# A change to a kernel

A Trainium2 kernel in raw Bass. Each change is traced through the code before it is run; then its result is given, and at the end why.

## The inputs

From the reference program:

~~~python
kernel_name = 'mk_early_fusion_d1_tok_img1024_r4_94a5b7'
~~~

The reference program's inputs, by name, type and shape:

~~~text
x: float32 [64, 3, 96, 96]
txt: float32 [64, 77, 256]
L0_tok_W: float32 [256, 768]
L0_tok_b: float32 [256]
L0_tok_cls_token: float32 [1, 1, 256]
L0_tok_pos_enc: float32 [1, 37, 256]
L0_attn_Wq: float32 [256, 256]
L0_attn_bq: float32 [256]
L0_attn_Wk: float32 [256, 256]
L0_attn_bk: float32 [256]
L0_attn_Wv: float32 [256, 256]
L0_attn_bv: float32 [256]
L0_attn_Wo: float32 [256, 256]
L0_attn_bo: float32 [256]
L0_ffn_gate_w: float32 [8, 256]
L0_ffn_w_gate: float32 [8, 128, 256]
L0_ffn_w_up: float32 [8, 128, 256]
L0_ffn_w_down: float32 [8, 256, 128]
~~~

## The kernel

This version passes the check below. Parts that the changes do not touch are left out, as marked.

~~~python
from contextlib import ExitStack
import numpy as np
import concourse.bass as bass
from concourse import mybir
F32 = mybir.dt.float32
F32R = mybir.dt.float32r
BF16 = mybir.dt.bfloat16
I32 = mybir.dt.int32
U32 = mybir.dt.uint32
ALU = mybir.AluOpType
ACT = mybir.ActivationFunctionType
AX_X = mybir.AxisListType.X
P = 128
# ... lines 14 to 21 left out
KC = D // P
# ... lines 23 to 28 left out
EXPERTS = 8
INNER = 128
REGION = TOKENS + P
ROW = D + 4
# ... lines 33 to 39 left out
TILES = (TOKENS + EXPERTS * (P - 1)) // P
# ... lines 41 to 56 left out
KGW = D + EXPERTS
RANK_AT, EARLY_AT = KC * KVW, 320
DUO = 2
RESULT_RING = 8
DUOS = TILES // DUO
# ... lines 62 to 64 left out
class Turn:
    def __init__(self, m, c, unroll=4):
        self.m, self.c, self.unroll, self.fixed = m, c, unroll, isinstance(m, int)
        self.n = unroll * m + c
    def __add__(self, k):
        return Turn(self.m, self.c + k, self.unroll)
    def __sub__(self, k):
        return Turn(self.m, self.c - k, self.unroll)
    def had(self, back):
        return not self.fixed or self.n - back >= 0
    def within(self, count):
        return not self.fixed or 0 <= self.n < count
    def upto(self, back=0, per=1):
        return per * (self.n - back + 1)
    def slot(self, ring):
        return self.c % ring
    def rounds(self, ring, back=0):
        return self.m * (self.unroll // ring) + (self.c - back) // ring + 1
def build(nc, x, txt, w_tok, pos, wq, bq, wkgv, wo, wo_rows, bias, drop, bias_kv, bo_col, wgu_in, wdown_in, ids, consts, slots, out):
    scratch = nc.dram_tensor("sorted_rows", (EXPERTS * REGION + P, ROW), F32, kind="Internal").ap()
    with ExitStack() as ctx:
        def sb(name, shape, dt=F32, at=ctx):
            return at.enter_context(nc.sbuf_tensor(name, shape, dt))
        def parts(name, shape, at=ctx):
            return sb(name + "_hi", shape, F32R, at), sb(name + "_lo", shape, F32R, at)
        def ps(name, shape):
            return ctx.enter_context(nc.psum_tensor(name, shape, F32))
        def sem(name):
            return ctx.enter_context(nc.semaphore(name))
        rows_all = sb("rows_all", [P, TILES, ROW])
        wq_hi, wq_lo = parts("wq", [P, KC, D])
# ... lines 96 to 101 stand in the diff
        gate_c = sb("gate_c", [P, KC, EXPERTS])
        bias_bf = sb("bias_bf", [P, KGW], BF16)
        z_eps = sb("z_eps", [P, 1])
        one_neg = sb("one_neg", [P, 1])
        ones_bf = sb("ones_bf", [P, TOK], BF16)
        earlier = sb("earlier", [TOK, TOK], BF16)
        half_neg = sb("half_neg", [P, 2])
        silu_ahead = sb("silu_ahead", [P, 1])
        ids_s = sb("ids_s", [TOK, IMAGES], I32)
        tail_rows = sb("tail_rows", [P, ROW])
        con_s = sb("con_s", [P, CONST_W])
        con, at = {}, 0
        for name, (height, width) in CONSTS.items():
            con[name] = con_s[0:height, at:at + width]
# ... lines 116 to 129 left out
        xnT_hi, xnT_lo = parts("xnT", [P, 2, KC, QW])
# ... lines 131 to 144 left out
        with ExitStack() as room:
            xp_hi, xp_lo = parts("xp", [P, X_RING, FC, P], room)
# ... lines 147 to 149 left out
            w_tok_hi, w_tok_lo = parts("w_tok", [P, FC, D], room)
# ... lines 151 to 155 left out
        with ExitStack() as room:
# ... lines 157 to 167 left out
            attnT_hi, attnT_lo = parts("attnT", [P, KC, 2 * TOK], room)
            rows = sb("rows", [TOK, 4, 2, ROW], at=room)
            stats2 = sb("stats2", [TOK, 2, 6], at=room)
            mv2 = sb("mv2", [TOK, 4, 2, 2], at=room)
            ve2 = sb("ve2", [TOK, 2], at=room)
            rstd2 = sb("rstd2", [TOK, 4, 2], at=room)
            mean_neg = sb("mean_neg", [TOK, 4, 2], at=room)
            ratio = sb("ratio", [TOK, 2], at=room)
            logits = sb("logits", [TOK, 2, 2, EXPERTS], at=room)
            top = sb("top", [TOK, 2, 2], at=room)
            top_n = sb("top_n", [TOK, 2, 2], at=room)
            ranked = sb("ranked", [TOK, 2, EXPERTS], at=room)
            first = sb("first", [TOK, 2], at=room)
            chosen = sb("chosen", [TOK, 2, 2, EXPERTS], BF16, room)
            tanh_top = sb("tanh_top", [TOK, 2, 2], at=room)
            route_w = sb("route_w", [TOK, 2], at=room)
# ... lines 184 to 190 stand in the diff
            result = sb("result", [P, RESULT_RING, D], at=room)
        staging = rows_all[:, TILES // 2:, :].rearrange("p t w -> p (t w)")
        X_UNIT = FC * P
        sizes = [4 * X_UNIT, FC * D, KC * (KGW + D), KC * D, KC * KGW, KC * D]
        starts = [sum(sizes[:n]) for n in range(len(sizes) + 1)]
        assert starts[-1] <= staging.shape[1]
        x_in, w_tok_raw, wkgv_raw, wq_raw, wo_raw, wo_rows_s = (staging[:, a:b] for a, b in zip(starts, starts[1:]))
        wkgv_k, wq_k = wkgv_raw.rearrange("p (k w) -> p k w", k=KC), wq_raw.rearrange("p (k w) -> p k w", k=KC)
        wo_gate = wo_raw.rearrange("p (k w) -> p k w", k=KC)[:, :, D:]
        b_kg = ps("b_kg", [P, 2, 512])
        b_v = ps("b_v", [P, 512])
        b_att = ps("b_att", [P, 2, 512])
        b_w = ps("b_w", [P, 2, 512])
        b_t = ps("b_t", [P, 512])
        b_x, b_gu = (b_v[:, :], b_t[:, :]), (b_kg[:, 0, :], b_kg[:, 1, :])
        b_act, b_down = b_w[:, 0, 0:DUO * P], b_w[:, 1, 0:DUO * D]
# ... lines 207 to 212 left out
            return b_att[0:TOK, int(p == PAIRS - 3), RANK_AT:RANK_AT + 2 * EXPERTS]
        early_held, early_ends = b_att[0:EXPERTS, 0, EARLY_AT:EARLY_AT + 1], b_att[0:1, 0, EARLY_AT:EARLY_AT + ENDS_W]
        early_before = b_att[0:EXPERTS, 0, EARLY_AT + 32:EARLY_AT + 33]
        region_ends, region_end = b_att[0:1, 1, RANK_AT:RANK_AT + EXPERTS], b_att[0:EXPERTS, 1, EARLY_AT:EARLY_AT + 1]
        tile_ends = b_att[0:1, 1, EARLY_AT + 32:EARLY_AT + 32 + ENDS_W]
        def duo(ring, m, rounds=2):
            first = m.slot(rounds) * DUO
            return ring[:, first:first + DUO]
        def tiles_of(m):
            return [Turn(0, DUO * m.n + k) for k in range(DUO)]
        s_const = sem("s_const")
        s_tokw = sem("s_tokw")
        s_tokw2 = sem("s_tokw2")
# ... lines 226 to 232 stand in the diff
        pos_split = sem("pos_split")
        pos_done = sem("pos_done")
        posb_ready = sem("posb_ready")
        weight_hi = sem("weight_hi")
        s_posb = sem("s_posb")
        w_hi = sem("w_hi")
        w_lo = sem("w_lo")
        weight_step = sem("weight_step")
        x_loaded = [sem(f"x_loaded{k}") for k in range(4)]
        x_hi_ready = sem("x_hi_ready")
        x_lo_ready = sem("x_lo_ready")
        unit_done = sem("unit_done")
        patches_ready = sem("patches_ready")
# ... lines 246 to 286 left out
        top_n_ready = sem("top_n_ready")
        ranked_ready = sem("ranked_ready")
        first_ready = sem("first_ready")
        chosen_ready = sem("chosen_ready")
        so_far_ready = sem("so_far_ready")
        tanh_ready = sem("tanh_ready")
        rank_done = sem("rank_done")
        place_ready = sem("place_ready")
        field_step = sem("field_step")
        scattered = [sem(f"scattered{k}") for k in range(4)]
        table_pe = sem("table_pe")
        table_step = sem("table_step")
        table_ready = sem("table_ready")
        tail_zeroed = sem("tail_zeroed")
# ... lines 301 to 307 stand in the diff
        turn_a_done = sem("turn_a_done")
        actT_ready = sem("actT_ready")
        down_done = sem("down_done")
        result_ready = sem("result_ready")
        early_pe = sem("early_pe")
        early_chain = sem("early_chain")
        early_ready = sem("early_ready")
        stored = [sem(f"stored{k}") for k in range(RESULT_RING)]
        SMALL_DMAS, WEIGHT_DMAS = 1, 7
        CONST_DMAS = 3
        EXPERT_LOAD = 16
        GU_STEPS, DOWN_STEPS = (8, 9, 11, 12, 14, 15, 17, 18), (22, 24)
        def ahead(eng, value):
            return value if isinstance(value, int) else eng.to_reg(value)
# ... lines 322 to 324 left out
        def zero_tails(eng, experts):
# ... lines 326 to 328 left out
            for register in tail:
                at = eng.snap(register, min_val=0, max_val=EXPERTS * REGION - P)
                eng.dma_start(scratch[bass.ds(at, P), :], tail_rows[:]).then_inc(tail_zeroed, 16)
# ... lines 332 to 355 left out
        def _(sp):
            def load_unit(u):
                k = u.slot(4)
                if u.had(4):
                    sp.wait_ge(x_lo_ready, u.upto(4))
                sp.dma_start(x_in[:, k * X_UNIT:(k + 1) * X_UNIT], x[bass.ds(u.n, 1)]).then_inc(x_loaded[k], 16)
            def load_text(n):
                p = Turn(0, n)
                if p.had(2):
                    sp.wait_ge(mv1_ready, p.upto(2))
                sp.dma_start(rows_all[CLS_AT + 1:TOK, 2 * n:2 * n + 2, 0:D],
                             txt[:, 2 * n:2 * n + 2]).then_inc(s_in[p.slot(2)], 16)
            def patch_rows(k):
                for image, t, first, end in row_pieces(ROW_SETS[k]):
                    at = first - image * PATCHES
                    sp.wait_ge(patches_ready, t + 1)
                    sp.dma_start(rows_all[at:at + end - first, image, 0:D],
# ... lines 373 to 379 stand in the diff
                        sp.wait_ge(patch_in[k], 16 * len(row_pieces(ROW_SETS[k])))
                half = slice(n * EXPERTS // 2, (n + 1) * EXPERTS // 2)
                sp.dma_start(wdown[:, half], wdown_in.rearrange("p (e d) -> p e d", e=EXPERTS)[:, half]).then_inc(s_down_w, 16)
            def cls_rows(n):
                half = slice(n * IMAGES // 2, (n + 1) * IMAGES // 2)
                sp.dma_start(rows_all[CLS_AT:CLS_AT + 1, half, 0:D],
                             cls_row[:].rearrange("p (a d) -> p a d", a=1).to_broadcast([1, IMAGES // 2, D])
                             ).then_inc(s_cls_rows, 16)
            W_HALF = FC // 2 * D
            sp.dma_start(pos_s[:], pos).then_inc(s_pos, 16)
            sp.dma_start(w_tok_raw[:, 0:W_HALF], w_tok[:, 0:W_HALF]).then_inc(s_tokw, 16)
            load_unit(Turn(0, 0))
            sp.dma_start(w_tok_raw[:, W_HALF:], w_tok[:, W_HALF:]).then_inc(s_tokw2, 16)
            load_unit(Turn(0, 1))
# ... lines 394 to 439 left out
            for n in range(6, PAIRS):
                if n < len(ROW_SETS):
                    patch_rows(n)
                if n in GU_STEPS:
                    load_expert(GU_STEPS.index(n))
                if n in DOWN_STEPS:
                    load_down(DOWN_STEPS.index(n))
                load_text(n)
            start = [sp.alloc_register(f"start{k}") for k in range(4)]
            def load_tile(t):
                k, m = t.slot(4), t.n // DUO
                if t.n % DUO == 0 and m >= 4:
                    sp.wait_ge(row_loaded[m % 4], 16 * DUO * (m // 4))
# ... lines 453 to 455 left out
                sp.dma_start(rows_all[:, t.n, :], scratch[bass.ds(at, P), :]).then_inc(row_loaded[m % 4], 16)
# ... lines 457 to 475 left out
        def _(pool):
# ... lines 477 to 492 left out
            def rstd2_of(p):
# ... lines 494 to 506 left out
                G.tensor_copy(rows[:, k, :, MEAN], mv2[:, k, :, 0]).then_inc(rstd2_step, 1)
# ... lines 508 to 522 left out
            def scatter(p):
# ... lines 524 to 527 left out
                G.tensor_copy(rows[:, k, :, ID].bitcast(I32), ids_s[:, 2 * p:2 * p + 2]).then_inc(field_step, 1)
                pool.wait_ge(field_step, 4 * p + 1)
                G.tensor_tensor(rows[:, k, :, GAIN], route_w[:], rstd2[:, k, :], ALU.mult).then_inc(field_step, 1)
# ... lines 531 to 533 left out
                for b in range(2):
                    G.indirect_dma_start(
                        out=scratch[0:EXPERTS * REGION, :],
                        out_offset=bass.IndirectOffsetOnAxis(ap=place[:, k, b:b + 1], axis=0),
                        in_=rows[:, k, b, :], in_offset=None).then_inc(scattered[k], 16)
# ... lines 539 to 596 left out
            def duo_step(j):
                if (j - 1).within(DUOS):
                    m = j - 1
                    pool.wait_ge(result_ready, m.upto())
                    for t in tiles_of(m):
                        k = t.slot(RESULT_RING)
                        G.indirect_dma_start(
                            out=out, out_offset=bass.IndirectOffsetOnAxis(ap=rows_all[:, t.n, ID:ID + 1].bitcast(I32), axis=0),
                            in_=result[:, k, :], in_offset=None,
                            bounds_check=TOKENS - 1, oob_is_err=False).then_inc(stored[k], 16)
            straight(range(1, DUOS + 1), duo_step)
        @block.scalar
        def _(act):
            S = nc.scalar
            def unit(u):
                k = u.slot(4)
                act.wait_ge(x_loaded[k], 16 * u.rounds(4))
                if u.had(X_RING):
                    act.wait_ge(unit_done, u.upto(X_RING))
# ... lines 616 to 621 stand in the diff
                    act.wait_ge(wo_done, p)
                S.copy(attnT_hi[:], turned(turn_attn_bank(p))).then_inc(attnT_hi_ready, 1)
            def tanh(p):
                act.wait_ge(top_n_ready, p + 1)
                if p >= 2:
                    act.wait_ge(field_step, 4 * (p - 1))
                S.activation(tanh_top[:, p % 2, :], top_n[:, p % 2, :], ACT.Tanh, scale=0.5).then_inc(tanh_ready, 1)
            def centred(p):
                act.wait_ge(rstd2_step, 5 * p + 2)
                for b in range(2):
                    last = S.activation(rows[:, p % 4, b, 0:D], rows[:, p % 4, b, 0:D], ACT.Identity,
                                        bias=mean_neg[:, p % 4, b:b + 1])
                last.then_inc(centred_ready, 1)
            def normalised(p):
# ... lines 636 to 638 left out
                for b in range(2):
                    last = S.activation(xn[:, b, 1:], rows_all[0:TOK, 2 * p + b, 1:D], ACT.Identity,
                                        bias=shift1[:, p % 8, b:b + 1], scale=rstd1[:, p % 8, b:b + 1])
                last.then_inc(xn_ready, 1)
            def keys(p):
# ... lines 644 to 646 left out
                S.copy(gate_part[:, p % 4], b_kg[0:TOK, :, D:KGW]).then_inc(gate_part_ready, 1)
                if p >= 1:
                    act.wait_ge(k_ready, p)
                S.activation(k_exp[:], b_kg[0:TOK, :, 0:D], ACT.Exp, bias=one_neg[0:TOK, :]).then_inc(kv_parts, 1)
            def values(p):
# ... lines 652 to 654 left out
                S.copy(v_sb[:, :, :, 0:P].rearrange("p b k e -> p (b k) e"),
                       b_v[0:TOK, :].rearrange("p (a e) -> p a e", e=P)).then_inc(v_ready, 1)
            def denominators(p):
# ... lines 658 to 661 left out
                S.activation(den[:].rearrange("p b (k h) -> p b k h", k=KC), heads[:, :, :, P:KVW], ACT.Identity,
                             bias=z_eps[0:TOK, :]).then_inc(den_done, 1)
            def tokens_high(p):
# ... lines 665 to 667 left out
                S.copy(xnT_hi[:, p % 2, :, 0:2 * TOK], turned()).then_inc(xnT_hi_ready, 1)
            def queries(p):
                act.wait_ge(q_done, p + 1)
                if p >= 1:
                    act.wait_ge(q_ready, p)
                for c in range(KC):
                    at = b_w[:, c, 0:2 * TOK]
                    S.activation(q_exp[:, c, :], at, ACT.Exp, bias=bq_s[:, c:c + 1])
                    last = S.activation(q_relu[:, c, :], at, ACT.Relu, bias=bq_s[:, c:c + 1])
                last.then_inc(q_parts, 1)
            def step(i):
                if 0 <= i - 2:
                    attention_high(i - 2)
                if 0 <= i - 4:
# ... lines 682 to 687 stand in the diff
                if 0 <= i - 3:
                    centred(i - 3)
                if 0 <= i - 1:
                    denominators(i - 1)
                if 0 <= i + 1 < PAIRS:
                    tokens_high(i + 1)
                if 0 <= i:
                    queries(i)
            def w_tok_part(h, arrived):
                half, at = slice(h * FC // 2, (h + 1) * FC // 2), slice(h * FC // 2 * D, (h + 1) * FC // 2 * D)
                act.wait_ge(arrived, 16)
                S.copy(w_tok_hi[:, half].rearrange("p f d -> p (f d)"), w_tok_raw[:, at]).then_inc(w_hi, 1)
            def positions(n):
                act.wait_ge(pos_done, n + 2)
                S.copy(posb[:, 2 * n:2 * n + 2].rearrange("p t d -> p (t d)"), pos_bank(n)).then_inc(posb_ready, 1)
            def positions_last():
                act.wait_ge(pos_done, 1)
                S.copy(posb[:, POS_TILES - 1], pos_bank(4)[:, 0:D]).then_inc(posb_ready, 1)
                S.copy(cls_row[:], pos_bank(4)[0:1, D:2 * D]).then_inc(posb_ready, 1)
            def weight_high(n):
# ... lines 708 to 713 left out
                S.copy(hi[:].rearrange("p k d -> p (k d)"), raw).then_inc(weight_hi, 1)
# ... lines 715 to 735 left out
                step(i)
            def act_turned(m):
                act.wait_ge(turn_a_done, m.upto())
                if m.had(3):
                    act.wait_ge(down_done, m.upto(3))
                S.copy(duo(actT, m, 3), b_act.rearrange("p (t n) -> p t n", t=DUO)).then_inc(actT_ready, 1)
            def gated(m):
                act.wait_ge(gu_done, m.upto())
                for t in tiles_of(m):
                    last = S.activation(silu_g[:, t.slot(4)], b_gu[m.slot(2)][:, t.slot(2) * D:t.slot(2) * D + INNER], ACT.Silu,
                                        scale=rows_all[:, t.n, GAIN:GAIN + 1])
                last.then_inc(silu_ready, 1)
            def rows_turned(m):
# ... lines 749 to 755 stand in the diff
                if j.within(DUOS):
                    gated(j)
                if (j + 2).within(DUOS):
                    rows_turned(j + 2)
            rows_turned(Turn(0, 0))
            attention_high(PAIRS - 2)
            S.activation(silu_ahead[:], bq_s[:, 0:1], ACT.Silu)
            tanh(PAIRS - 4)
            gated(Turn(0, 0))
            denominators(PAIRS - 1)
            rows_turned(Turn(0, 1))
            centred(PAIRS - 3)
            attention_high(PAIRS - 1)
# ... lines 769 to 776 left out
            straight(range(3, DUOS + 1), duo_step)
        @block.vector
        def _(dve):
            V = nc.vector
            def low(to, whole, high):
                return V.tensor_tensor(to, whole, high.bitcast(F32), ALU.subtract)
# ... lines 783 to 790 left out
            def w_tok_part(h):
                half, at = slice(h * FC // 2, (h + 1) * FC // 2), slice(h * FC // 2 * D, (h + 1) * FC // 2 * D)
                dve.wait_ge(w_hi, h + 1)
                low(w_tok_lo[:, half].rearrange("p f d -> p (f d)"), w_tok_raw[:, at],
                    w_tok_hi[:, half].rearrange("p f d -> p (f d)")).then_inc(w_lo, 1)
            def position():
# ... lines 797 to 803 left out
                low(pos_r[POS_LOW:, SEL_W:], pos_s[POS_LOW:, SEL_W:], pos_r[POS_LOW:, SEL_W:]).then_inc(pos_split, 1)
# ... lines 805 to 810 left out
            def patches_out(t):
                dve.wait_ge(unit_done, t.upto())
# ... lines 813 to 815 left out
            def unit(u):
                k = u.slot(4)
                dve.wait_ge(x_hi_ready, u.upto())
                low(xp_lo[:, u.slot(X_RING)].rearrange("p f n -> p (f n)"), x_in[:, k * X_UNIT:(k + 1) * X_UNIT],
                    xp_hi[:, u.slot(X_RING)].rearrange("p f n -> p (f n)")).then_inc(x_lo_ready, 1)
                if u.had(2):
                    patches_out(u - 2)
            def stats(src, to, mv, done, ready, p):
                for b in range(2):
                    last = V.bn_stats(to[:, b, :], src(b))
                last.then_inc(done, 1)
                dve.wait_ge(done, p + 1)
                for b in range(2):
                    last = V.bn_aggr(mv[:, b, :], to[:, b, :])
# ... lines 830 to 844 left out
            def tokens_low(p):
                dve.wait_ge(xnT_hi_ready, p + 1)
                low(xnT_lo[:, p % 2, :, 0:2 * TOK], turned(), xnT_hi[:, p % 2, :, 0:2 * TOK]).then_inc(xnT_lo_ready, 1)
            def attention_low(p):
                dve.wait_ge(attnT_hi_ready, p + 1)
                low(attnT_lo[:], turned(turn_attn_bank(p)), attnT_hi[:]).then_inc(attnT_lo_ready, 1)
# ... lines 851 to 868 left out
            def residual(p):
# ... lines 870 to 872 left out
                V.tensor_tensor(rows[:, p % 4, :, 0:D], out_banks(p)[0:TOK, :, 0:D],
# ... lines 874 to 881 left out
            def stats_2(p):
# ... lines 883 to 885 left out
                stats(lambda b: rows[:, p % 4, b, 0:D], stats2, mv2[:, p % 4], stats2_done, mv2_ready, p)
# ... lines 887 to 916 left out
                    dve.wait_ge(rank_done, p - 1)
                V.tensor_tensor(chosen[:, p % 2], ranked[:],
                                first[:].rearrange("p (b a) -> p b a", a=1).to_broadcast([TOK, 2, EXPERTS]),
                                ALU.is_equal).then_inc(chosen_ready, 1)
            def places(p):
                dve.wait_ge(rank_done, p + 1)
                if p < PAIRS - 3:
                    dve.wait_ge(kvm_done, p + 4)
                else:
                    dve.wait_ge(place_ready, p)
                if p == PAIRS - 2:
                    dve.wait_ge(wo_done, PAIRS)
                for b in range(2):
                    last = V.tensor_tensor_reduce(place_e[:, b, :], rank_bank(p)[:, b * EXPERTS:(b + 1) * EXPERTS],
# ... lines 931 to 936 stand in the diff
            def early_count():
                dve.wait_ge(early_pe, 1)
                dve.wait_ge(kvm_done, EARLY_PAIRS + 4)
                early_link(V.tensor_scalar(early_i[:, 0:1], early_held, con["c_regcol"][:, 0:1], None, ALU.subtract), 1)
                early_link(V.tensor_scalar(early_i[:, 1:2], early_i[:, 0:1], P.bit_length() - 1, None, ALU.logical_shift_right), 2)
                early_link(V.tensor_copy(early_f[:, 0:1], early_i[:, 1:2]), 3)
            def early_ends_out():
                dve.wait_ge(early_pe, 2)
                dve.wait_ge(kvm_done, EARLY_PAIRS + 5)
                V.tensor_copy(ends[:, 0], early_ends)
                early_link(V.tensor_scalar(early_f[:, 1:2], early_before, -1.0, float(EARLY_TILES), ALU.mult, ALU.add), 4)
            def over_slots(ap):
                return ap.rearrange("p (a e) -> p a e", a=1).to_broadcast([1, EARLY_TILES, EXPERTS])
            def early_slots():
# ... lines 951 to 962 left out
            def step(i):
                if 0 <= i - 1:
                    masked(i - 1)
                if i == EARLY_PAIRS + 4:
                    early_count()
                if i == EARLY_PAIRS + 5:
                    early_ends_out()
                if 0 <= i - 4:
                    places(i - 4)
                if i == EARLY_PAIRS + 5:
                    early_slots()
                if i == EARLY_PAIRS + 6:
                    early_rows()
                if 0 <= i - 2:
                    attention_low(i - 2)
                if 0 <= i - 1:
# ... lines 979 to 984 stand in the diff
                    keys(i)
                if 0 <= i - 2:
                    residual(i - 2)
                    gate_logits(i - 2)
                if 0 <= i - 1:
                    attention(i - 1)
                if 0 <= i + 1 < PAIRS:
                    tokens_low(i + 1)
                if 0 <= i - 2:
                    stats_2(i - 2)
            def gate_centred():
                dve.wait_ge(gate_pe, 1)
                V.tensor_tensor(gate_c[:], wkgv_k[:, :, D:KGW], gate_mean.rearrange("p (k e) -> p k e", k=1).to_broadcast([P, KC, EXPERTS]),
# ... lines 998 to 1003 left out
            def weight_low(n):
                whole, high, to = ((wkgv_raw, wkgv_hi, wkgv_lo), (wq_raw, wq_hi, wq_lo), (wo_raw, wo_hi, wo_lo))[n]
                dve.wait_ge(weight_hi, n + 1)
                low(to[:].rearrange("p k d -> p (k d)"), whole, high[:].rearrange("p k d -> p (k d)")).then_inc(weight_step, 1)
            def room_setup():
                for n in (PT - 2, PT - 1):
                    patches_out(Turn(0, n))
                dve.wait_ge(patches_ready, PT)
                V.memset(v_sb[:, :, :, P:], 1.0)
                V.memset(rows[:, :, :, ID + 1:], 0.0).then_inc(room_ready, 1)
            units(dve, unit, [
                position, lambda: w_tok_part(0), 0, lambda: w_tok_part(1), 1, 2, 3, 4, 5, tables, *range(6, 10),
                gate_centred, 10, 11, gate_columns, 12, lambda: weight_low(0), 13, lambda: weight_low(1), lambda: step(-2), 14,
# ... lines 1017 to 1022 stand in the diff
                    if m.had(2):
                        dve.wait_ge(turn_a_done, m.upto(2))
                    for t in tiles_of(m):
                        up = t.slot(2) * D + INNER
                        last = V.scalar_tensor_tensor(act_u[:, t.slot(4)], b_gu[m.slot(2)][:, up:up + INNER], rows_all[:, t.n, GAIN:GAIN + 1],
                                                      silu_g[:, t.slot(4)], ALU.mult, ALU.mult)
                    last.then_inc(act_ready, 1)
            def duo_step(j):
                activated(j)
                if (j - 1).within(DUOS):
                    m = j - 1
                    dve.wait_ge(down_done, m.upto())
                    if m.had(RESULT_RING // DUO):
                        for t in tiles_of(m):
                            dve.wait_ge(stored[t.slot(RESULT_RING)], 16 * t.rounds(RESULT_RING, RESULT_RING))
                    for t in tiles_of(m):
                        at = t.slot(2) * D
# ... lines 1040 to 1045 stand in the diff
            def late_count():
                dve.wait_ge(table_pe, 1)
                V.tensor_copy(tail_at[:], region_ends).then_inc(table_ready, 1)
                table_link(V.tensor_scalar(held_i[:, 0:1], region_end, con["c_regcol"][:, 0:1], float(P - 1), ALU.subtract, ALU.add), 1)
                table_link(V.tensor_scalar(held_i[:, 1:2], held_i[:, 0:1], P.bit_length() - 1, None, ALU.logical_shift_right), 2)
                table_link(V.tensor_copy(tiles_f[:, 0:1], held_i[:, 1:2]), 3)
                table_link(V.tensor_tensor(tiles_f[:, 1:2], tiles_f[:, 0:1], early_f[:, 2:3], ALU.subtract), 4)
            def late_slots():
                dve.wait_ge(table_pe, 2)
                table_link(V.tensor_copy(ends[:, 1], tile_ends), 5)
                table_link(V.tensor_tensor(past[:], slots_s[:, 0:EARLY_TILES * EXPERTS].rearrange("p (t e) -> p t e", t=EARLY_TILES),
                                           over_slots(ends[:, 1, 0:EXPERTS]), ALU.is_ge), 6)
                V.tensor_reduce(slot_e[:], past[:], AX_X, ALU.add)
                table_link(V.tensor_tensor(past_n[:], past[:], over_slots(ends[:, 1, EXPERTS:2 * EXPERTS]), ALU.mult), 7)
            def late_rows():
                table_link(V.tensor_reduce(slot_s[:], past_n[:], AX_X, ALU.add), 8)
                table_link(V.scalar_tensor_tensor(slot_r[:], slot_s[:], -float(P), slots_s[:, EARLY_TILES * EXPERTS:],
                                                  ALU.mult, ALU.add), 9)
                table_link(V.scalar_tensor_tensor(slot_r2[:], slot_e[:], float(REGION), slot_r[:], ALU.mult, ALU.add), 10)
                V.tensor_scalar(slot_row[:, EARLY_TILES:], slot_r2[:], ends[:, 1, 2 * EXPERTS:], float(EXPERTS * REGION),
# ... lines 1066 to 1071 stand in the diff
            route(PAIRS - 3)
            activated(Turn(0, 0))
# ... lines 1074 to 1083 stand in the diff
            places(PAIRS - 2)
            route(PAIRS - 1)
            duo_step(Turn(0, 2))
            places(PAIRS - 1)
            late_count()
            stats_2(PAIRS - 1)
            duo_step(Turn(0, 3))
            late_slots()
            late_rows()
            straight(range(4, DUOS + 1), duo_step)
        @block.tensor
        def _(pe):
            T = nc.tensor
            def product(to, left, right, start, stop):
                (left_hi, left_lo), (right_hi, right_lo) = left, right
                T.matmul(to, left_hi, right_hi, start=start, stop=False)
                T.matmul(to, left_hi, right_lo, start=False, stop=False)
                return T.matmul(to, left_lo, right_hi, start=False, stop=stop)
            def unit(u):
                xk = u.slot(X_RING)
                if u.had(4):
                    pe.wait_ge(patches_ready, u.upto(4))
                pe.wait_ge(x_lo_ready, u.upto())
                for f in range(FC):
                    if u.fixed and u.n == 0 and f % (FC // 2) == 0:
                        pe.wait_ge(w_lo, f // (FC // 2) + 1)
                    last = product(patch_bank(u), (xp_hi[:, xk, f, :], xp_lo[:, xk, f, :]),
                                   (w_tok_hi[:, f, :], w_tok_lo[:, f, :]), f == 0, f == FC - 1)
                last.then_inc(unit_done, 1)
            def rank(p):
# ... lines 1114 to 1127 left out
                T.matmul(ranks, earlier[:], chosen[:, p % 2].rearrange("p b e -> p (b e)"), start=True, stop=False)
                T.matmul(ranks[:, EXPERTS:], ones_bf[0:TOK, :], chosen[:, p % 2, 0, :], start=False, stop=False)
                for b in range(2):
                    last = T.matmul(ranks, ones_bf[:, :], so_far[:, p % 2, b:b + 1, :].to_broadcast([P, 2, EXPERTS]),
                                    start=False, stop=(b == 1))
                last.then_inc(rank_done, 1)
            def key_value(p):
# ... lines 1135 to 1140 left out
                for b in range(2):
                    for c in range(KC):
                        last = T.matmul(b_att[:, b, c * KVW:(c + 1) * KVW], k_sb[:, b, c * P:(c + 1) * P],
                                        v_sb[:, b, c, :], start=True, stop=True)
                last.then_inc(kvm_done, 1)
            def turn_attention(p):
# ... lines 1147 to 1150 left out
                for c in range(KC):
                    for b in range(2):
                        at = (2 * c + b) * TOK
                        last = T.transpose(turn_attn_bank(p)[:, at:at + TOK], attn[:, b, c * P:(c + 1) * P], ident[0:TOK, 0:TOK])
                last.then_inc(turn_attn_done, 1)
            def project(p):
# ... lines 1157 to 1161 left out
                for b in range(2):
                    to = b_kg[0:TOK, b, 0:KGW]
                    for k in range(KC):
                        last = product(to, (xnT_hi[:, k_, k, tokens[b]], xnT_lo[:, k_, k, tokens[b]]),
# ... lines 1166 to 1169 left out
                for b in range(2):
                    to = b_v[0:TOK, b * D:(b + 1) * D]
                    for k in range(KC):
                        last = product(to, (xnT_hi[:, k_, k, tokens[b]], xnT_lo[:, k_, k, tokens[b]]),
                                       (wkgv_hi[:, k, KGW:], wkgv_lo[:, k, KGW:]), k == 0, k == KC - 1)
                last.then_inc(kvp_done, 1)
            def project_out(p):
# ... lines 1177 to 1180 left out
                for b in range(2):
                    to = out_banks(p)[0:TOK, b, 0:KGW]
                    T.matmul(to, ones_bf[:], bias_bf[:], start=True, stop=False)
                    for c in range(KC):
                        at = slice(b * TOK, (b + 1) * TOK)
                        last = product(to, (attnT_hi[:, c, at], attnT_lo[:, c, at]), (wo_hi[:, c, :], wo_lo[:, c, :]),
                                       False, c == KC - 1)
                last.then_inc(wo_done, 1)
            def apply(p):
# ... lines 1190 to 1193 left out
                for b in range(2):
                    for c in range(KC):
                        last = T.matmul(b_att[0:TOK, b, c * KVW:(c + 1) * KVW], qT[:, c, b * TOK:(b + 1) * TOK],
                                        kv_sb[:, b, c, :], start=True, stop=True)
                last.then_inc(apply_done, 1)
            def turn_tokens(p):
# ... lines 1200 to 1204 left out
                for k in range(KC):
                    for b in range(2):
                        at = (2 * k + b) * TOK
                        last = T.transpose(b_t[:, at:at + TOK], xn[:, b, k * P:(k + 1) * P], ident[0:TOK, 0:TOK])
                last.then_inc(turn_done, 1)
            def queries(p):
# ... lines 1211 to 1214 left out
                for c in range(KC):
                    for k in range(KC):
                        w = slice(c * P, (c + 1) * P)
                        last = product(b_w[:, c, 0:QW], (wq_hi[:, k, w], wq_lo[:, k, w]),
                                       (xnT_hi[:, p % 2, k, :], xnT_lo[:, p % 2, k, :]), k == 0, k == KC - 1)
                last.then_inc(q_done, 1)
            def early_count():
                pe.wait_ge(so_far_ready, EARLY_PAIRS)
                pe.wait_ge(attn_ready, EARLY_PAIRS + 3)
                for b in range(2):
                    last = T.matmul(early_held, so_far[:, EARLY_PAIRS % 2, b, :], ones_bf[:, 0:1], start=(b == 0), stop=(b == 1))
                last.then_inc(early_pe, 1)
            def early_slots():
                pe.wait_ge(early_chain, 3)
                pe.wait_ge(attn_ready, EARLY_PAIRS + 4)
                T.matmul(early_ends, early_f[:, 0:1], con["c_tri"], start=True, stop=True)
                T.matmul(early_before, con["c_before"], early_f[:, 0:1], start=True, stop=True).then_inc(early_pe, 1)
# ... lines 1232 to 1254 left out
            def gate_centre():
# ... lines 1256 to 1258 left out
                for k in range(KC):
                    last = T.matmul(gate_mean, average[:], wkgv_k[:, k, D:KGW], start=(k == 0), stop=(k == KC - 1))
                last.then_inc(gate_pe, 1)
            def gate_weights():
                pe.wait_ge(gate_step, 1)
                for c in range(KC):
                    for k in range(KC):
                        at = k * D + c * P
                        T.matmul(wo_gates[:, c * EXPERTS:(c + 1) * EXPERTS], wo_rows_s[:, at:at + P], gate_c[:, k, :],
                                 start=(k == 0), stop=(k == KC - 1))
                for k in range(KC):
                    last = T.matmul(bo_gate, bo_s[:, k, :], gate_c[:, k, :], start=(k == 0), stop=(k == KC - 1))
# ... lines 1271 to 1282 left out
            def position(t, bank, at):
                start = t * P % PATCHES
                return T.matmul(bank[:, at:at + D], pos_r[:, start:start + P], pos_r[:, SEL_W:], start=True, stop=True)
            def positions():
                pe.wait_ge(pos_split, 2)
                position(POS_TILES - 1, pos_bank(4), 0)
                T.matmul(pos_bank(4)[0:1, D:2 * D], pos_r[:, SEL_W - 1:SEL_W], pos_r[:, SEL_W:],
                         start=True, stop=True).then_inc(pos_done, 1)
                for n in range(4):
                    position(2 * n, pos_bank(n), 0)
                    position(2 * n + 1, pos_bank(n), D).then_inc(pos_done, 1)
            positions()
            units(pe, unit, [0, 1, 2, lambda: pe.wait_ge(posb_ready, 2), *range(3, 9), gate_centre, 9, 10, gate_weights,
                             *range(11, 17), lambda: early_step(-1), 17])
            pe.wait_ge(s_posb, 2)
            pe.wait_ge(weight_step, 3)
            pe.wait_ge(bias_step, 12)
            pe.wait_ge(patches_ready, PT)
            for i in range(PAIRS):
                step(i)
            def expert(t):
                return pe.snap(expert_of[t.n // EXPERT_LOAD % 2][t.slot(EXPERT_LOAD)], min_val=0, max_val=EXPERTS - 1)
# ... lines 1305 to 1313 stand in the diff
                    pe.wait_ge(logits_ready, PAIRS - 1)
                for t in tiles_of(m):
                    last = T.transpose(b_act[:, t.slot(2) * P:(t.slot(2) + 1) * P], act_u[:, t.slot(4)], ident)
                last.then_inc(turn_a_done, 1)
            def turn_rows(m):
                if m.n == 0:
                    pe.wait_ge(v_ready, PAIRS)
                if m.n == 1:
                    pe.wait_ge(attnT_lo_ready, PAIRS - 1)
                pe.wait_ge(row_loaded[m.n % 4], 16 * DUO * (m.n // 4 + 1))
                for t in tiles_of(m):
                    for k in range(KC):
                        at = (t.slot(2) * KC + k) * P
                        last = T.transpose(b_x[m.slot(2)][:, at:at + P], rows_all[:, t.n, k * P:(k + 1) * P], ident)
                last.then_inc(turn_x_done, 1)
            def down(m):
                pe.wait_ge(actT_ready, m.upto())
                if m.had(1):
                    pe.wait_ge(result_ready, m.upto(1))
                for t in tiles_of(m):
                    e = expert(t)
                    last = T.matmul(b_down[:, t.slot(2) * D:(t.slot(2) + 1) * D], actT[:, t.slot(6)],
                                    wdown[:, bass.ds(e, 1), :], start=True, stop=True)
                last.then_inc(down_done, 1)
            def duo_step(j):
                g = DUO * j.n // EXPERT_LOAD + 1
# ... lines 1340 to 1346 stand in the diff
                if j.within(DUOS):
                    gate_up(j, 1).then_inc(gu_done, 1)
                if (j - 1).within(DUOS):
                    down(j - 1)
                if (j + 2).within(DUOS):
                    turn_rows(j + 2)
# ... lines 1353 to 1361 stand in the diff
                pe.wait_ge(so_far_ready, PAIRS)
                for b in range(2):
                    T.matmul(region_ends, ones_bf[:, 0:1], so_far[:, PAIRS % 2, b, :], start=(b == 0), stop=(b == 1))
                for b in range(2):
                    last = T.matmul(region_end, so_far[:, PAIRS % 2, b, :], ones_bf[:, 0:1], start=(b == 0), stop=(b == 1))
                last.then_inc(table_pe, 1)
            def late_slots():
                pe.wait_ge(table_step, 4)
                T.matmul(tile_ends, tiles_f[:, 1:2], con["c_tri"], start=True, stop=False)
                T.matmul(tile_ends, early_f[:, 2:3], con["c_gap"], start=False, stop=True).then_inc(table_pe, 1)
            rank(PAIRS - 4)
            turn_rows(Turn(0, 0))
            key_value(PAIRS - 1)
            turn_attention(PAIRS - 2)
# ... lines 1376 to 1391 left out
            straight(range(4, DUOS + 1), duo_step)
# ... lines 1393 to 1411 left out
    packed, at = np.zeros((P, CONST_W), f), 0
# ... lines 1413 to 1434 left out
def bias_columns(bo):
    s = zeros(P, KC, BIAS_R)
    for row in BIAS_ROWS:
        s[:, :, row] = bo.reshape(KC, P).T
# ... lines 1439 to 1442 left out
    at = np.concatenate([np.arange(1, PATCHES + 1), [0], np.arange(PATCHES + 1, TOK)])
    return (np.arange(IMAGES)[None, :] * TOK + at[:, None]).astype(np.int32)
def kernel(**inputs):
# ... lines 1446 to 1454 left out
    layout = {
        "x": patches.transpose(0, 3, 2, 1).reshape(PT, P, -1),
        "txt": v["txt"].transpose(1, 0, 2),
        "w_tok": chunks(v["tok_W"].T).reshape(P, -1),
        "pos": stacked(_np.concatenate([selectors(), _np.concatenate([
            v["tok_pos_enc"][0, 1:], v["tok_b"][None], v["tok_cls_token"].reshape(1, D), v["tok_pos_enc"][0, 0:1]])], axis=1)),
        "wq": chunks(v["attn_Wq"].T).reshape(P, -1),
        "bq": v["attn_bq"].reshape(KC, P).T,
        "wkgv": chunks(_np.concatenate([v["attn_Wk"].T, v["ffn_gate_w"].T, v["attn_Wv"].T], axis=1)).reshape(P, -1),
        "wo": chunks(_np.concatenate([v["attn_Wo"].T, zeros(D, EXPERTS)], axis=1)).reshape(P, -1),
# ... lines 1465 to 1469 left out
        "wgu_in": _np.concatenate([v["ffn_w_gate"], v["ffn_w_up"]], axis=1).transpose(2, 0, 1)
               .reshape(KC, P, EXPERTS, 2 * INNER).transpose(1, 2, 0, 3).reshape(P, -1),
# ... lines 1472 to 1486 left out
~~~

## The check

Each version is built for the chip and then run in the instruction-level simulator with its race detector on. The run must end, and the outputs must be finite and agree with the reference within bounds. A version can fail by a data race, a semaphore race, a deadlock, NaN or inf, wrong values, a read of memory that it has not written, or a refusal by the build. The simulator fills memory that was never written with NaN and refuses most reads of bytes that still belong to an earlier tile.

## Change 1, to the kernel above

~~~diff
--- before.py
+++ after.py
@@ -96,6 +96,7 @@
         wkgv_hi, wkgv_lo = parts("wkgv", [P, KC, KGW + D])
         wo_hi, wo_lo = parts("wo", [P, KC, KGW])
         wgu = sb("wgu", [P, EXPERTS, KC, 2 * INNER])
+        wgu_hi, wgu_lo = parts("wgu", [P, EXPERTS, 2 * INNER])
         bq_s = sb("bq_s", [P, KC])
         slots_s = sb("slots_s", [1, SLOT_W])
         cls_row = sb("cls_row", [1, D])
@@ -184,7 +185,8 @@
             place_e = sb("place_e", [TOK, 2, EXPERTS], at=room)
             place_f = sb("place_f", [TOK, 4, 2], at=room)
             place = sb("place", [TOK, 4, 2], I32, room)
-            xsT = sb("xsT", [P, 6, KC, P], at=room)
+            xsT = sb("xsT", [P, 6, P], at=room)
+            xsT_hi, xsT_lo = parts("xsT", [P, 6, P], room)
             silu_g = sb("silu_g", [P, 4, INNER], at=room)
             act_u = sb("act_u", [P, 4, INNER], at=room)
             actT = sb("actT", [P, 6, P], at=room)
@@ -226,7 +228,7 @@
         s_small = sem("s_small")
         s_weights = sem("s_weights")
         s_down_w = sem("s_down_w")
-        s_expert_w = sem("s_expert_w")
+        s_expert_w = [sem(f"s_expert_w{e}") for e in range(EXPERTS)]
         s_prep = sem("s_prep")
         s_cls_rows = sem("s_cls_rows")
         s_pos = sem("s_pos")
@@ -301,7 +303,10 @@
         row_loaded = [sem(f"row_loaded{k}") for k in range(4)]
         centred_ready = sem("centred_ready")
         turn_x_done = sem("turn_x_done")
+        gu_hi_ready = sem("gu_hi_ready")
+        gu_lo_ready = sem("gu_lo_ready")
         xsT_ready = sem("xsT_ready")
+        xsT_lo_ready = sem("xsT_lo_ready")
         gu_done = sem("gu_done")
         silu_ready = sem("silu_ready")
         act_ready = sem("act_ready")
@@ -373,7 +378,7 @@
                                  patch_out[first - t * P:end - t * P, t]).then_inc(patch_in[k], 16)
             def load_expert(e):
                 sp.dma_start(wgu[:, e], wgu_in[:, e * KC * 2 * INNER:(e + 1) * KC * 2 * INNER]
-                             .rearrange("p (k d) -> p k d", k=KC)).then_inc(s_expert_w, 16)
+                             .rearrange("p (k d) -> p k d", k=KC)).then_inc(s_expert_w[e], 16)
             def load_down(n):
                 if n == 0:
                     for k in range(len(ROW_SETS)):
@@ -616,6 +621,9 @@
                 S.copy(xp_hi[:, u.slot(X_RING)].rearrange("p f n -> p (f n)"), x_in[:, k * X_UNIT:(k + 1) * X_UNIT]).then_inc(x_hi_ready, 1)
             def turned(bank=b_t):
                 return bank[:, 0:4 * TOK].rearrange("p (k t) -> p k t", k=KC)
+            def gate_up_high(e):
+                act.wait_ge(s_expert_w[e], 16)
+                S.copy(wgu_hi[:, e], wgu[:, e, 0]).then_inc(gu_hi_ready, 1)
             def attention_high(p):
                 act.wait_ge(turn_attn_done, p + 1)
                 if p >= 1:
@@ -682,6 +690,8 @@
                     tanh(i - 4)
                 if 0 <= i + 1 < PAIRS:
                     normalised(i + 1)
+                if i - 2 in GU_STEPS:
+                    gate_up_high(GU_STEPS.index(i - 2))
                 if 0 <= i:
                     keys(i)
                     values(i)
@@ -749,7 +759,9 @@
                 act.wait_ge(turn_x_done, m.upto())
                 if m.had(3):
                     act.wait_ge(gu_done, m.upto(3))
-                S.copy(duo(xsT, m, 3).rearrange("p t k n -> p (t k n)"), b_x[m.slot(2)]).then_inc(xsT_ready, 1)
+                rows = b_x[m.slot(2)].rearrange("p (t k n) -> p t k n", t=DUO, k=KC)
+                S.copy(duo(xsT_hi, m, 3), rows[:, :, 0])
+                S.copy(duo(xsT, m, 3), rows[:, :, 1]).then_inc(xsT_ready, 1)
             def duo_step(j):
                 if (j - 1).within(DUOS):
                     act_turned(j - 1)
@@ -931,6 +943,9 @@
                                                   chosen[:, p % 2, b, :], 1.0, 0.0, ALU.mult, ALU.add,
                                                   place_f[:, p % 4, b:b + 1])
                 last.then_inc(place_ready, 1)
+            def gate_up_low(e):
+                dve.wait_ge(gu_hi_ready, e + 1)
+                low(wgu_lo[:, e], wgu[:, e, 0], wgu_hi[:, e]).then_inc(gu_lo_ready, 1)
             def early_link(ins, count):
                 ins.then_inc(early_chain, 1)
                 dve.wait_ge(early_chain, count)
@@ -979,6 +994,8 @@
                     queries(i - 1)
                 if 0 <= i + 2 < PAIRS:
                     stats_1(i + 2)
+                if i - 3 in GU_STEPS:
+                    gate_up_low(GU_STEPS.index(i - 3))
                 if 0 <= i - 3:
                     route(i - 3)
                 if 0 <= i:
@@ -1017,6 +1034,11 @@
                 lambda: weight_low(2), 15, 16, 17, lambda: step(-1), room_setup])
             for i in range(PAIRS):
                 step(i)
+            def rows_low(m):
+                if m.within(DUOS):
+                    dve.wait_ge(xsT_ready, m.upto())
+                    low(duo(xsT_lo, m, 3), b_x[m.slot(2)].rearrange("p (t k n) -> p t k n", t=DUO, k=KC)[:, :, 0],
+                        duo(xsT_hi, m, 3)).then_inc(xsT_lo_ready, 1)
             def activated(m):
                 if m.within(DUOS):
                     dve.wait_ge(silu_ready, m.upto())
@@ -1040,6 +1062,7 @@
                         last = V.scalar_tensor_tensor(result[:, t.slot(RESULT_RING)], rows_all[:, t.n, 0:D], rows_all[:, t.n, MEAN:MEAN + 1],
                                                       b_down[:, at:at + D], ALU.add, ALU.add)
                     last.then_inc(result_ready, 1)
+                rows_low(j + 2)
             def table_link(ins, count):
                 ins.then_inc(table_step, 1)
                 dve.wait_ge(table_step, count)
@@ -1066,6 +1089,7 @@
                                 ALU.add, ALU.min)
                 V.tensor_scalar(slot_expert[:, EARLY_TILES:], slot_e[:], float(EXPERTS - 1), None, ALU.min).then_inc(table_ready, 1)
             masked(PAIRS - 1)
+            rows_low(Turn(0, 0))
             places(PAIRS - 4)
             attention_low(PAIRS - 2)
             queries(PAIRS - 1)
@@ -1074,10 +1098,12 @@
             attention(PAIRS - 1)
             residual(PAIRS - 2)
             gate_logits(PAIRS - 2)
+            rows_low(Turn(0, 1))
             places(PAIRS - 3)
             attention_low(PAIRS - 1)
             route(PAIRS - 2)
             stats_2(PAIRS - 2)
+            rows_low(Turn(0, 2))
             duo_step(Turn(0, 1))
             residual(PAIRS - 1)
             gate_logits(PAIRS - 1)
@@ -1305,9 +1331,9 @@
             def gate_up(m, n):
                 t = tiles_of(m)[n]
                 e, to = expert(t), b_gu[m.slot(2)][:, n * D:n * D + 2 * INNER]
-                for k in range(KC):
-                    last = T.matmul(to, xsT[:, t.slot(6), k, :], wgu[:, bass.ds(e, 1), k, :], start=(k == 0), stop=(k == KC - 1))
-                return last
+                product(to, (xsT_hi[:, t.slot(6), :], xsT_lo[:, t.slot(6), :]),
+                        (wgu_hi[:, bass.ds(e, 1), :], wgu_lo[:, bass.ds(e, 1), :]), True, False)
+                return T.matmul(to, xsT[:, t.slot(6), :], wgu[:, bass.ds(e, 1), 1, :], start=False, stop=True)
             def turn_act(m):
                 pe.wait_ge(act_ready, m.upto())
                 if m.n == 0:
@@ -1340,7 +1366,7 @@
                 if j.slot(EXPERT_LOAD // DUO) == 4 and 1 < g < TILES // EXPERT_LOAD:
                     load_experts(g)
                 if j.within(DUOS):
-                    pe.wait_ge(xsT_ready, j.upto())
+                    pe.wait_ge(xsT_lo_ready, j.upto())
                     gate_up(j, 0)
                 if (j - 1).within(DUOS):
                     turn_act(j - 1)
@@ -1353,9 +1379,9 @@
             def first_duo(m):
                 pe.wait_ge(k_ready, PAIRS)
                 pe.wait_ge(gate_part_ready, PAIRS)
-                pe.wait_ge(s_expert_w, 16 * EXPERTS)
+                pe.wait_ge(gu_lo_ready, EXPERTS)
                 pe.wait_ge(s_down_w, 16 * len(DOWN_STEPS))
-                pe.wait_ge(xsT_ready, m.upto())
+                pe.wait_ge(xsT_lo_ready, m.upto())
                 gate_up(m, 0)
                 gate_up(m, 1).then_inc(gu_done, 1)
             def late_count():
~~~

### Trace

1. The hunks in order.
- `wgu_hi, wgu_lo`: two F32R tensors [P, 8, 256] are added for the whole kernel.
- `xsT` shrinks to [P, 6, P]; `xsT_hi, xsT_lo` [P, 6, P] are added in the second room.
- `s_expert_w` becomes eight semaphores.
- `gu_hi_ready`, `gu_lo_ready` and `xsT_lo_ready` are added.
- `load_expert` increments `s_expert_w[e]`.
- ACT `gate_up_high(e)` is added, called in `step(i)` when `i - 2 in GU_STEPS`.
- `rows_turned` makes two copies, into `xsT_hi` (k = 0) and `xsT` (k = 1).
- DVE `gate_up_low(e)` is added, called when `i - 3 in GU_STEPS`.
- DVE `rows_low(m)` is added; it is called for 0, 1 and 2 by hand and as `rows_low(j + 2)` in `duo_step`.
- PE `gate_up` runs three F32R matmuls and one F32 matmul; the PE waits move to `xsT_lo_ready` and `gu_lo_ready`.

2. Names and space. `parts("wgu")` makes `wgu_hi` and `wgu_lo`, which differ from `wgu`; `xsT` likewise. Growth is 8 × 256 × 4 × 2 = 16,384 bytes for weights. The `xsT` family goes from 6 × 2 × 128 × 4 = 6,144 to 9,216 bytes, so the total growth is 19,456 bytes per partition. Many allocations and constants are left out, so a total cannot be formed. This stays a modest residual risk. Ten semaphores are added, and the full list is also cut.

3. Shapes and arithmetic. `b_x[...]` is 512 wide, viewed as t = 2, k = 2, n = 128. `rows[:, :, 0]` is [P, 2, 128], and `duo(xsT_hi, m, 3)` is [P, 2, 128] too. The local name `rows` lives only inside `rows_turned`, so `centred` still sees the tensor. `wgu[:, e, 0]` and `wgu_hi[:, e]` are both [P, 256]. In `gate_up`, k = 0 comes from high·high + high·low + low·high, and k = 1 from plain F32 `xsT` against `wgu[:, e, 1, :]`. The contraction is complete; only the small low·low term is dropped, as `product` does for the other projections.

4. The accumulation group. Is one group with mixed operand types sound? `product(..., True, False)` starts with `start=True`, and the next three have `start=False`, into the same 256 columns of one bank. All write fp32 to PSUM. `project_out` already mixes bf16 with F32R in one group. By the Trainium skill's PSUM page, the first matmul clears the bits and the rest accumulate. The other tile's group, n = 1, starts in the same bank only after n = 0 has all four matmuls issued. Its `first_mm` clears bits but not data, and n = 0 needs no more accumulation. Closed.

5. Operand legality. `low` in `rows_low` has one PSUM input and one SBUF input and writes SBUF. The Trainium skill's PSUM page allows at most one PSUM tensor input to VectorE. `gate_up_low` has two SBUF inputs, both starting at partition 0, so the quadrant hang condition does not arise. The high halves are written as F32R by ACT and the low halves as F32R by DVE.

6. Weight split ordering. `GU_STEPS` is 8, 9, 11, 12, 14, 15, 17, 18. ACT handles them at i = 10, 11, 13, ... 20; DVE at i = 11, 12, 14, ... 21. `DOWN_STEPS` reaches 24 inside `range(6, PAIRS)`, so these steps should all exist and all eight increments are made. First expert: SP issues at n = 8, ACT waits `s_expert_w[0]` for 16, copies, and increments `gu_hi_ready` to 1; DVE waits 1. Expert 7 ends with `gu_lo_ready` at 8, which `first_duo` waits for. Could ACT at i = 10 block the load it waits for? SP reaches n = 8 after `load_text(7)`, which waits `mv1_ready` 6, made by `stats_1(5)` at DVE step 3. Closed. One semaphore per DMA also means that each wait names one load.

7. Does PE still see raw `wgu[:, e, 1]`? It no longer waits on the DMA semaphore, but `gu_lo_ready` 8 follows `gu_hi_ready`, which follows all eight `s_expert_w[e]`. Every byte has landed, whatever the run-time `e` is.

8. Ring of three for `xsT`. For m = 3 ACT waits `gu_done` 1 before rewriting slots 0 and 1. PE gate_up(0) came after `xsT_lo_ready` 1, so DVE had finished reading `xsT_hi`. DVE writes `xsT_lo` for m = 3 after `xsT_ready` 4, hence after `gu_done` 1. The first ACT copy carries no increment of its own; the second does, and the Trainium skill calls the ACT queue strict FIFO, so the increment on the second covers the first as with `q_exp` and `q_relu`. Closed.

9. PSUM reuse of `b_x`. PE `duo_step(j)` waits `xsT_lo_ready` j + 1 and only then writes the same bank in `turn_rows(j + 2)`. Both the ACT and the new DVE read of duo j are finished. ACT and DVE never read the bank together, since DVE waits `xsT_ready`. For duo 0, `first_duo` waits `xsT_lo_ready` 1.
Does the tail `turn_attention(PAIRS - 1)` touch a bank still read by `rows_low`? `turn_attn_bank` and its waits are left out. If it is `b_v`, `attention(PAIRS - 1)`, which it needs, sits after `rows_low(0)` on DVE, so it is safe for duo 0. If it is `b_t`, the waits cannot be read. This stays open but is not a shown fault.

10. Trips. `rows_low` is called for 0, 1, 2, then 3, 4, 5 in `duo_step` 1, 2, 3, then `j + 2` up to DUOS − 1, where `within(DUOS)` stops it. Count is DUOS, in order, so `xsT_lo_ready` matches `upto()`.

11. Deadlock in the tail. `rows_low(0)` follows `masked(PAIRS - 1)`; ACT's `rows_turned(0)` is first in its tail and PE's `turn_rows(0)` needs only `rank(PAIRS - 4)` before it, whose `chosen` comes from `route(PAIRS - 4)` at the last step. `rows_low(0)` precedes `activated(0)`, which needs `gu_done` 1, which needs `xsT_lo_ready` 1. Right order. `rows_low(1)` needs `turn_rows(1)`, which waits `attnT_lo_ready` PAIRS − 1, given earlier by `attention_low(PAIRS - 2)`.

12. `rows_low(2)` sits after `attention_low(PAIRS - 1)`, `route(PAIRS - 2)` and `stats_2(PAIRS - 2)`, so a `project_out(PAIRS - 1)` queued before the third turn can proceed. `rows_low(4)` at DVE `duo_step(2)` precedes `stats_2(PAIRS - 1)`: could ACT hold `centred(PAIRS - 1)` before `rows_turned(4)`? DVE `activated(2)` already needed `gated(2)` in the same ACT `duo_step(2)`, so `centred(PAIRS - 1)` must come after that function. The same argument holds for PE's `down(1)` and `turn_rows(4)`. The exact ACT and PE tail orders are left out.

13. Steady state. At j = 10, DVE waits ACT `rows_turned(12)`, which needs `gu_done` 10 and `turn_x_done` 13. PE's `turn_rows(12)` follows `down(9)`, which needs `result_ready` 9. None waits for `rows_low(12)`. No cycle.

14. Weighing. No printed line gives a fault. The residual risks are the space growth and the unseen tail orders and banks. The riskiest new access is DVE's second read of `b_x` in `rows_low`, closed by `pe.wait_ge(xsT_lo_ready, j.upto())` before `turn_rows(j + 2)`. The forecast is a pass.

Verdict before the run: it passes the check (chance of passing: 77 in 100).

### Result

The version passed the check. It also gave the right result on a Trainium2 chip.

## Why change 1 passed

A near version failed with a data race:

~~~text
PsumBankConflict: PSUM bank conflict (core 0): DVE READ(b_v) and the earlier Activation READ(b_v) both use PSUM bank 2, partitions 0-31, and nothing orders them: the earlier instruction is Activation instruction #509 and engine DVE is only synchronized with Activation instructions through #508.
Prior Instruction I-3753 : ACT TensorCopy out=[dt.float32@xsT_set:[[768, 128], [1, 256]]] in=[dt.float32@b_v_set+128:[[512, 128], [256, 2], [1, 128]]]  update:S[xsT_ready]++1
[cut]
~~~

From that version to this one:

~~~diff
--- before.py
+++ after.py
@@ -306,5 +306,4 @@
         gu_hi_ready = sem("gu_hi_ready")
         gu_lo_ready = sem("gu_lo_ready")
-        xsT_hi_ready = sem("xsT_hi_ready")
         xsT_ready = sem("xsT_ready")
         xsT_lo_ready = sem("xsT_lo_ready")
@@ -762,5 +761,5 @@
                     act.wait_ge(gu_done, m.upto(3))
                 rows = b_x[m.slot(2)].rearrange("p (t k n) -> p t k n", t=DUO, k=KC)
-                S.copy(duo(xsT_hi, m, 3), rows[:, :, 0]).then_inc(xsT_hi_ready, 1)
+                S.copy(duo(xsT_hi, m, 3), rows[:, :, 0])
                 S.copy(duo(xsT, m, 3), rows[:, :, 1]).then_inc(xsT_ready, 1)
             def duo_step(j):
@@ -1038,5 +1037,5 @@
             def rows_low(m):
                 if m.within(DUOS):
-                    dve.wait_ge(xsT_hi_ready, m.upto())
+                    dve.wait_ge(xsT_ready, m.upto())
                     low(duo(xsT_lo, m, 3), b_x[m.slot(2)].rearrange("p (t k n) -> p t k n", t=DUO, k=KC)[:, :, 0],
                         duo(xsT_hi, m, 3)).then_inc(xsT_lo_ready, 1)
@@ -1369,5 +1368,4 @@
                 if j.within(DUOS):
                     pe.wait_ge(xsT_lo_ready, j.upto())
-                    pe.wait_ge(xsT_ready, j.upto())
                     gate_up(j, 0)
                 if (j - 1).within(DUOS):
@@ -1385,5 +1383,4 @@
                 pe.wait_ge(s_down_w, 16 * len(DOWN_STEPS))
                 pe.wait_ge(xsT_lo_ready, m.upto())
-                pe.wait_ge(xsT_ready, m.upto())
                 gate_up(m, 0)
                 gate_up(m, 1).then_inc(gu_done, 1)
~~~

The weak place is the new VectorE read of `b_x` in `rows_low`. ScalarE reads the same bank twice in `rows_turned`: the k = 0 half into `xsT_hi`, then the k = 1 half into `xsT`. What keeps the engines apart is `dve.wait_ge(xsT_ready, m.upto())`, because `xsT_ready` is incremented by the second copy, ScalarE's last read of that duo's bank.

The near version waited on `xsT_hi_ready`, incremented by the first copy. Its data dependency was met, since `xsT_hi` was written, but the second copy could still be reading. The message names exactly that pair: a DVE read of `b_v` against Activation I-3753, whose output is `xsT_set` and whose update is `xsT_ready`; DVE was synchronized only through the instruction before it. The columns differ (the copy starts at `b_v_set+128`), but the rule, from the Trainium skill's PSUM page, is per bank and quadrant, reads against reads included.

On the other side, `xsT_lo_ready` follows `xsT_ready`, so PE's `pe.wait_ge(xsT_lo_ready, j.upto())` covers both copies and the subtraction before `turn_rows(j + 2)` overwrites the bank. That also makes the dropped PE waits on `xsT_ready` redundant.

The trace in hindsight. The forecast was right. Step 9 decided it: "ACT and DVE never read the bank together, since DVE waits `xsT_ready`"; step 8 had noted that the increment is on the second copy. No step's conclusion was found false, but step 11's "needs only `rank(PAIRS - 4)` before it" is too strong: the printed `turn_rows` also makes duo 0 wait on `v_ready` and `row_loaded[0]`.

Step 2 counted the growth but could form no total, because allocations are left out; the build now shows that it fits. Step 9's doubt over `turn_attn_bank`, and the tail orders of steps 11 and 12, also rested partly on left-out lines. The passing run found no race or deadlock there in the simulator, and the chip run gave the right result. Step 14 named `b_x` as the riskiest access but credited PE's wait before `turn_rows(j + 2)`; the near version's failure shows that the VectorE wait on `xsT_ready`, closed in step 9, is equally needed.

To carry over. When a second engine is added as a reader of a PSUM bank, check that its wait covers the first engine's last access to that bank and quadrant, not merely the instruction that produced its operand; two reads of disjoint columns still conflict.
